# A change to a kernel

A Trainium2 kernel in raw Bass. Each change is traced through the code before it is run; then its result is given, and at the end why.

## The inputs

From the reference program:

~~~python
kernel_name = 'mk_seq_preln_d1_jaxref_r4_4bebd8'
~~~

The reference program's inputs, by name, type and shape:

~~~text
L0_attn_x: float32 [4, 2048, 256]
L0_attn_Wq: float32 [256, 128]
L0_attn_bq: float32 [128]
L0_attn_Wk: float32 [256, 128]
L0_attn_bk: float32 [128]
L0_attn_Wv: float32 [256, 128]
L0_attn_bv: float32 [128]
L0_attn_Wa: float32 [256, 1]
L0_attn_ba: float32 [1]
L0_attn_Wb: float32 [256, 1]
L0_attn_bb: float32 [1]
L0_attn_Wg: float32 [256, 128]
L0_attn_bg: float32 [128]
L0_attn_Wo: float32 [128, 256]
L0_attn_bo: float32 [256]
L0_ffn_gamma_x: float32 [256]
L0_ffn_gamma_slot: float32 [256]
L0_ffn_slot_embeds: float32 [8, 128, 256]
L0_ffn_w1: float32 [256, 1024]
L0_ffn_w2: float32 [1024, 256]
~~~

## The kernel

This version passes the check below. Parts that the changes do not touch are left out, as marked.

~~~python
import math
from contextlib import ExitStack
import concourse.bass as bass
import numpy as np
from concourse import mybir
F32 = mybir.dt.float32
F16 = mybir.dt.float16
ALU = mybir.AluOpType
ACT = mybir.ActivationFunctionType
AX = mybir.AxisListType
P = 128
B = 4
T = 2048
D = 256
C = 128
KD = D // P
NCH = T // P
KVW = 2 * C + 2
# ... lines 19 to 30 left out
WSCALE = 64.0
ESHIFT = 12 * math.log(2)
PARTS3 = ((0, 0), (0, 1), (1, 0))
BS = 16
# ... lines 35 to 41 stand in the diff
CONSTW = C_EYE + BS
def constants():
    s, t = np.arange(P)[:, None], np.arange(P)[None, :]
# ... lines 45 to 50 left out
def attention(nc, io, x1_dram, X_dram, M_dram, ident_m, ident16, seT, w1s, w2s, XT0):
    held = []
    with ExitStack() as ctx:
        def sb(name, shape, dt=F32):
            return ctx.enter_context(nc.sbuf_tensor(name, shape, dt))
# ... lines 56 to 63 left out
        wqg = sb("wqg", [P, KD, 2 * C])
        wkv2 = [sb(f"wkv_{n}", [P, KD, KVW], F16) for n in "hl"]
        wqg2 = [sb(f"wqg_{n}", [P, KD, 2 * C], F16) for n in "hl"]
        wo = sb("wo", [P, D])
        bkv = sb("bkv", [P, KVW])
        bq = sb("bq", [P, 1])
        bg = sb("bg", [P, 1])
# ... lines 71 to 86 left out
        qT = two("qT", [P, B, P])
        qTg = two("qTg", [P, B, P])
        gateT = two("gateT", [P, B, P])
        ab = sb("ab", [P, B, 2])
        db = sb("db", [P, B, P])
        junk = sb("junk", [P, B, C])
        kn2 = sb("kn2", [P, B])
        krn = sb("krn", [P, B])
        kh = two("kh", [P, B, C])
        khd = two("khd", [P, B, C])
# ... lines 97 to 108 left out
        X0 = sb("X0", [P, B, C])
        S = sb("S", [P, B, C])
        R = sb("R", [P, B, C])
        U = sb("U", [P, B, C])
# ... lines 113 to 140 left out
        bank = [ctx.enter_context(nc.psum_tensor(f"a_bank{n}", [P, 512], F32)) for n in range(8)]
        by_batch = [k[:, :].rearrange("p (b t) -> p b t", b=B) for k in bank]
# ... lines 143 to 151 left out
        (stats_ok, mv_ok, rstd_a, rstd_ok, shift_ok, xn_ok, xnT_ps, xhT_ok, xlT_ok, kv_ps, kv_ok, kn_ok,
         krn_a, krn_ok, kh_ok, ab_ok, q_ps, q_ok, gate_ps, gate_ok, alpha_ps, db_ok, gam_ok, gbc_ok, kT_ps, kT_ok,
         kk_ps, M_ok, kTg_ok, qTg_ok, khd_ok, moff_ok, xres_ok) = map(sem, (
             "stats_ok mv_ok rstd_a rstd_ok shift_ok xn_ok xnT_ps xhT_ok xlT_ok kv_ps kv_ok kn_ok "
             "krn_a krn_ok kh_ok ab_ok q_ps q_ok gate_ps gate_ok alpha_ps db_ok gam_ok gbc_ok kT_ps kT_ok "
             "kk_ps M_ok kTg_ok qTg_ok khd_ok moff_ok xres_ok").split())
        (M_out, Mrep_in, tmp_ok, col_ok, base_ok, Z0_ok, ZT_ps, ZT_ok, P1T_ps, P1T_ok, Z_ps, Z_ok) = map(sem, (
            "M_out Mrep_in tmp_ok col_ok base_ok Z0_ok ZT_ps ZT_ok P1T_ps P1T_ok Z_ps Z_ok").split())
        (kr_ps, rt_ps, X0_ok, S_ok, U_ps, U_ok, UT_ps, UT_ok, R_ps, R_ok, sc_ps, PT_ok, OT_ps, OT_ok, y_ps, x1_ok,
         x1_out, stats2_ok, mv2_ok, guard_ok, var2_ok, rvar_ok, shift2_a, shift2_ok, xf_ok, Xh_ok, Xl_ok,
         X_out) = map(sem, (
             "kr_ps rt_ps X0_ok S_ok U_ps U_ok UT_ps UT_ok R_ps R_ok sc_ps PT_ok OT_ps OT_ok y_ps x1_ok "
# ... lines 164 to 166 left out
             "ident_in XT0_in mix_in sq_ok sn_g srn_ok gxs_ok slg_ok slh_ok sll_ok "
             "w1g_ok w1h_ok w2h_ok seT_ps seT_ok").split())
        N_CONSTS = 13 * 16
# ... lines 170 to 187 stand in the diff
            return v if isinstance(v, int) else eng.snap(eng.to_reg(v))
        def x_arrived(c, q):
            return 8 * (c - q) + 16
# ... lines 191 to 193 left out
        def _(sp):
            def load(c, q):
                if later(c, 2):
                    n = value(sp, c - 1)
                    sp.wait_ge(xn_ok, n)
                    sp.wait_ge(xres_ok, n)
                sp.dma_start(x[q][:, :, :], io["L0_attn_x"][:, bass.ds(c * P, P), :].rearrange("b p d -> p b d"))\
                    .then_inc(x_in[q], 16)
            def blocks_out(c):
                sp.wait_ge(M_ok, c + 1)
                for e in range(NBK):
                    sp.dma_start(M_dram[e],
                                 M[e * BS:(e + 1) * BS, :, e * BS:(e + 1) * BS]).then_inc(M_out, 16)
            def blocks_in(c):
                out, used = value(sp, 16 * NBK * (c + 1)), value(sp, c)
                sp.wait_ge(M_out, out)
                if later(c, 1):
# ... lines 211 to 217 stand in the diff
                    .then_inc(x1_out, 16)
            def store_high(c):
                n = value(sp, c + 1)
# ... lines 221 to 235 left out
            load(0, 0)
            sp.dma_start(const[:, C_ID:C_ID + P], io["const"][:, C_ID:C_ID + P]).then_inc(ident_in, 16)
            for dst, src in (
                (wkv[:, :, 0:C], io["L0_attn_Wk"].rearrange("(k p) n -> p k n", p=P)),
                (wkv[:, :, C:2 * C], io["L0_attn_Wv"].rearrange("(k p) n -> p k n", p=P)),
                (wkv[:, :, 2 * C:2 * C + 1], io["L0_attn_Wa"].rearrange("(k p) n -> p k n", p=P)),
                (wkv[:, :, 2 * C + 1:], io["L0_attn_Wb"].rearrange("(k p) n -> p k n", p=P)),
# ... lines 243 to 246 left out
            load(1, 1)
            for dst, src in (
                (slots_in, io["L0_ffn_slot_embeds"].rearrange("e p d -> p e d")),
                (gx[:, :], bcast(io["L0_ffn_gamma_x"], D)),
                (gs[:, :], bcast(io["L0_ffn_gamma_slot"], D)),
                (gx_col[:, :], io["L0_ffn_gamma_x"].rearrange("(k p) -> p k", p=P)),
                (w1_in, io["L0_ffn_w1"].rearrange("(k p) n -> p k n", p=P)),
# ... lines 254 to 267 stand in the diff
                    store_high(i)
                if local:
# ... lines 270 to 276 stand in the diff
        def _(pool):
            pool.dma_start(bq[:, :], io["L0_attn_bq"].rearrange("(p n) -> p n", n=1),
                           allow_slow_non_contiguous=True).then_inc(cols_in, 16)
            pool.dma_start(bg[:, :], io["L0_attn_bg"].rearrange("(p n) -> p n", n=1),
# ... lines 281 to 287 left out
            def norm(c):
                n = c + 1
                pool.wait_ge(mv_ok, n)
                if later(c, 1):
                    pool.wait_ge(xn_ok, c)
                pool.tensor_tensor(rstd[:, :], mv[:, :, 1], ln_eps[:, :], ALU.add)
                pool.tensor_tensor(shift[:, :], pool_zeros[:, :], mv[:, :, 0], ALU.subtract).then_inc(rstd_a, 1)
                pool.wait_ge(rstd_a, n)
                pool.tensor_tensor(rstd[:, :], rstd[:, :], neg_half[:, :], ALU.pow).then_inc(rstd_ok, 1)
                pool.wait_ge(rstd_ok, n)
                pool.tensor_tensor(shift[:, :], shift[:, :], rstd[:, :], ALU.mult).then_inc(shift_ok, 1)
            def residual(c, q):
                pool.wait_ge(x_in[q], x_arrived(c, q))
                if isinstance(c, int) and c == 0:
                    pool.wait_ge(consts_in, N_CONSTS)
                if later(c, 2):
                    pool.wait_ge(x1_ok, c)
                pool.tensor_tensor(xres[q][:, :, :], x[q][:, :, :], over_batches(bo[:, :], D), ALU.add)\
                    .then_inc(xres_ok, 1)
            def key_norms(c):
                n = value(pool, c + 1)
                pool.wait_ge(pool_consts, 1)
                pool.wait_ge(kn_ok, n)
                pool.tensor_scalar(krn[:, :], kn2[:, :], NORM_EPS2, None, ALU.max).then_inc(krn_a, 1)
                pool.wait_ge(krn_a, n)
                pool.tensor_tensor(krn[:, :], krn[:, :], neg_half[:, :], ALU.pow).then_inc(krn_ok, 1)
            def spread_beta(c):
                pool.wait_ge(ab_ok, c + 1)
                if later(c, 1):
# ... lines 317 to 323 left out
            def decayed_queries(c, q):
                pool.wait_ge(q_ok, c + 1)
                pool.tensor_tensor(qTg[q][:, :, :], qT[q][:, :, :], gbc[q][:, :, :], ALU.mult).then_inc(qTg_ok, 1)
# ... lines 327 to 331 left out
            def spread_blocks(c, q):
                pool.wait_ge(base_ok, c + 1)
                pool.tensor_tensor(
                    Z[q][:, :, :].rearrange("p b (e t) -> p b e t", t=BS),
                    Zc[:, :, :].rearrange("p b (a t) -> p b a t", a=1).broadcast_to([P, B, NBK, BS]),
                    const[:, C_BLOCK:C_BLOCK + P].rearrange("p (a e t) -> p a e t", a=1, t=BS)
                    .broadcast_to([P, B, NBK, BS]), ALU.mult).then_inc(Z0_ok, 1)
            def output_norm(c):
                n = c + 1
                pool.wait_ge(var2_ok, n)
                pool.tensor_tensor(rvar[:, :], var2[:, :], neg_half[:, :], ALU.pow)
# ... lines 343 to 362 stand in the diff
                    cut(e, q, 1)
                    cut(e, q, 2)
                if isinstance(i, int) and i == -1:
# ... lines 366 to 369 left out
            steps(pool, step)
        @block.vector
        def _(dve):
# ... lines 373 to 377 left out
            def statistics_in(c, q, b):
                if b == 0:
                    n = value(dve, x_arrived(c, q))
                    dve.wait_ge(dve_consts, 1)
                    dve.wait_ge(x_in[q], n)
                last = dve.bn_stats(stats[:, b, :], x[q][:, b, :])
                if b == B - 1:
                    last.then_inc(stats_ok, 1)
            def moments_in(c, b):
                if b == 0:
                    n = value(dve, c + 1)
                    dve.wait_ge(dve_consts, 1)
                    dve.wait_ge(stats_ok, n)
                    if later(c, 1):
                        m = value(dve, c)
                        dve.wait_ge(dve_consts, 1)
                        dve.wait_ge(shift_ok, m)
                last = dve.bn_aggr(mv[:, b, :], stats[:, b, :])
                if b == B - 1:
                    last.then_inc(mv_ok, 1)
            def turned_low(c, h):
                dve.wait_ge(xhT_ok, 2 * c + 1 + h)
                hs = slice(2 * h, 2 * h + 2)
# ... lines 401 to 407 stand in the diff
                dve.wait_ge(alpha_ps, c + 1)
                dve.wait_ge(db_ok, c + 1)
                for b in range(B):
                    last = dve.tensor_tensor_scan(gamb[q][:, b, :], by_batch[7][:, b, :], db[:, b, :], 0.0,
                                                  ALU.mult, ALU.add)
                last.then_inc(gam_ok, 1)
            def decays_from_start(c, q):
                for b in range(B):
                    last = dve.tensor_tensor_scan(gbc[q][:, b, :], by_batch[7][:, b, :], zeros[:, :], 1.0,
                                                  ALU.mult, ALU.add)
                last.then_inc(gbc_ok, 1)
            def system(c, q):
                dve.wait_ge(gam_ok, c + 1)
                dve.wait_ge(kk_ps, c + 1)
                if later(c, 1):
                    dve.wait_ge(moff_ok, NLV * c)
                    dve.wait_ge(M_out, 16 * NBK * c)
# ... lines 425 to 431 stand in the diff
                    col = Zc[:, :, s:s + 1].broadcast_to([P, B, BS - 1 - s])
                dve.tensor_tensor(tmp[:, :, s + 1:], Mrep[:, s, :, s + 1:], col, ALU.mult).then_inc(tmp_ok, 1)
            def column(c, s):
                dve.wait_ge(tmp_ok, s + 1)
                if s == 0:
                    if later(c, 1):
# ... lines 438 to 447 left out
            def doubling(c, q, n):
                l = LEVELS[n]
                dve.wait_ge(Z_ps, NLV * c + n + 1)
                Zr = side(Z[q][:, :, :].rearrange("p b t -> p (b t)"), l, 1)
                dve.tensor_tensor(Zr, Zr, packed(bank[3][:, 0:B * P // 2], l), ALU.subtract).then_inc(Z_ok, 1)
            def right_side(c, q):
                dve.wait_ge(kr_ps, c + 1)
                dve.tensor_tensor(X0[:, :, :], kvab[q][:, :, C:2 * C], by_batch[0], ALU.subtract).then_inc(X0_ok, 1)
            def next_state(c, q, b):
                if b == 0:
                    dve.wait_ge(R_ps, c + 1)
                last = dve.scalar_tensor_tensor(R[:, b, :], R[:, b, :], gbc[q][:, b, P - 1:P], by_batch[0][:, b, :],
                                                ALU.mult, ALU.add)
                if b == B - 1:
                    last.then_inc(R_ok, 1)
            def weights(c, q):
                dve.wait_ge(sc_ps, c + 1)
                dve.tensor_tensor(PT[:, :, :], by_batch[1], gamb[q][:, :, :], ALU.mult).then_inc(PT_ok, 1)
            def gated(c, q):
                dve.wait_ge(OT_ps, c + 1)
                dve.tensor_tensor(OT[:, :, :], by_batch[2], gateT[q][:, :, :], ALU.mult).then_inc(OT_ok, 1)
            def residual(c, q):
                dve.wait_ge(xres_ok, c + 1)
                dve.wait_ge(x1_out, 16 * c + 16)
                for h in range(2):
                    hs = slice(2 * h, 2 * h + 2)
                    dve.wait_ge(y_ps, 2 * c + h + 1)
                    last = dve.tensor_tensor(x1[:, hs, :], xres[q][:, hs, :],
                                             bank[h][:, :].rearrange("p (b d) -> p b d", b=2), ALU.add)
                last.then_inc(x1_ok, 1)
# ... lines 478 to 484 left out
            def moments(c):
                n = value(dve, c + 1)
                dve.wait_ge(dve_consts, 1)
                dve.wait_ge(stats2_ok, n)
                for b in range(B):
                    last = dve.bn_aggr(mv2[:, b, :], stats2[:, b, :])
                last.then_inc(mv2_ok, 1)
                dve.wait_ge(mv2_ok, n)
                dve.tensor_scalar(guard[:, :], mv2[:, :, 1], RMS_GUARD, RMS_GUARD * LN_EPS, ALU.mult, ALU.add)\
                    .then_inc(guard_ok, 1)
# ... lines 495 to 500 left out
            def mixture_weights(step):
                if step == 1:
# ... lines 503 to 505 left out
                    for k in range(KD):
                        last = dve.tensor_scalar(w1_g[:, k, :], w1_in[:, k, :], gx_col[:, k:k + 1], WSCALE,
                                                 ALU.mult, ALU.mult)
                    last.then_inc(w1g_ok, 1)
                elif step == 2:
                    dve.tensor_scalar(w2s[:, 0, :, :], w2_in, WSCALE, None, ALU.mult).then_inc(w2h_ok, 1)
                elif step == 3:
                    dve.wait_ge(w1g_ok, 1)
                    dve.tensor_copy(w1s[:, 0, :, :], w1_g).then_inc(w1h_ok, 1)
                elif step == 4:
                    dve.wait_ge(w2h_ok, 1)
                    dve.scalar_tensor_tensor(w2s[:, 1, :, :], w2_in, WSCALE, w2s[:, 0, :, :],
                                             ALU.mult, ALU.subtract)
                elif step == 5:
# ... lines 520 to 534 left out
            def prepare():
# ... lines 536 to 540 left out
                for w, w2 in ((wkv, wkv2), (wqg, wqg2)):
                    dve.tensor_scalar(w2[0][:, :, :], w[:, :, :], WSCALE, None, ALU.mult).then_inc(dve_consts, 1)
                for n, (w, w2) in enumerate(((wkv, wkv2), (wqg, wqg2))):
# ... lines 544 to 610 stand in the diff
                    mixture_weights(4)
                if state:
# ... lines 613 to 615 left out
                if double:
                    doubling(d, r, 2)
                if first:
                    mixture_weights(5)
            steps(dve, step)
        @block.scalar
        def _(act):
            for dst, src in (
                (wqg[:, :, 0:C], io["L0_attn_Wq"].rearrange("(k p) n -> p k n", p=P)),
                (wqg[:, :, C:], io["L0_attn_Wg"].rearrange("(k p) n -> p k n", p=P)),
                (bkv[:, 0:C], bcast(io["L0_attn_bk"], C)),
                (bkv[:, C:2 * C], bcast(io["L0_attn_bv"], C)),
                (bkv[:, 2 * C:2 * C + 1], bcast(io["L0_attn_ba"], 1)),
                (bkv[:, 2 * C + 1:], bcast(io["L0_attn_bb"], 1)),
# ... lines 630 to 637 left out
            act.activation(table[:, :], zeros[:, 0:1], ACT.Sigmoid)
            def normalise(c, q):
                act.wait_ge(shift_ok, c + 1)
                for b in range(B):
                    last = act.activation(xn[:, b, :], x[q][:, b, :], ACT.Identity, bias=shift[:, b:b + 1],
                                          scale=rstd[:, b:b + 1])
                last.then_inc(xn_ok, 1)
            def turned_x(c, h):
                act.wait_ge(xnT_ps, 2 * c + 1 + h)
                act.copy(xhT[:, :, 2 * h:2 * h + 2, :], bank[5 + h][:, :].rearrange("p (k b t) -> p k b t", k=KD, b=2))\
                    .then_inc(xhT_ok, 1)
            def key_norms(c, q):
                act.wait_ge(kv_ok, B * (c + 1))
                for b in range(B):
                    last = act.activation(junk[:, b, :], kvab[q][:, b, 0:C], ACT.Square, accum_out=kn2[:, b:b + 1])
                last.then_inc(kn_ok, 1)
                if later(c, 1):
                    act.wait_ge(gam_ok, c)
# ... lines 656 to 662 stand in the diff
                for b in range(B):
                    last = act.activation(kh[q][:, b, :], kvab[q][:, b, 0:C], ACT.Identity, scale=krn[:, b:b + 1])
# ... lines 665 to 671 stand in the diff
                if later(c, 1):
                    act.wait_ge(kTg_ok, c)
                act.copy(kT[:, :, :], by_batch[5]).then_inc(kT_ok, 1)
            def decayed(c, q):
                act.wait_ge(kh_ok, c + 1)
                act.wait_ge(gam_ok, c + 1)
                for b in range(B):
                    last = act.activation(khd[q][:, b, :], kh[q][:, b, :], ACT.Identity,
                                          scale=gamb[q][:, b, P - 1:P])
                last.then_inc(khd_ok, 1)
            def turned_Z(c, n):
                l = LEVELS[n]
                act.wait_ge(ZT_ps, NLV * c + n + 1)
                act.copy(packed(ZT[:, :], l), side(bank[3][:, :], l, 0)).then_inc(ZT_ok, 1)
            def products(c, n):
                l = LEVELS[n]
                act.wait_ge(P1T_ps, NLV * c + n + 1)
                act.copy(side(P1T[:, n, :], l, 0), packed(bank[4][:, 0:B * P // 2], l)).then_inc(P1T_ok, 1)
            def turned_state(c):
                act.wait_ge(rt_ps, c + 1)
                act.copy(S[:, :, :], by_batch[1]).then_inc(S_ok, 1)
            def updates(c):
                act.wait_ge(U_ps, c + 1)
                act.copy(U[:, :, :], by_batch[2]).then_inc(U_ok, 1)
            def turned_updates(c):
                act.wait_ge(UT_ps, c + 1)
                act.copy(UT[:, :, :], by_batch[2]).then_inc(UT_ok, 1)
            def normalised(c):
                act.wait_ge(shift2_ok, c + 1)
                act.wait_ge(Xl_ok, c + 1)
                for b in range(B):
                    last = act.activation(xf[:, b, :], x1[:, b, :], ACT.Identity, bias=shift2[:, b:b + 1],
                                          scale=rvar[:, b:b + 1])
# ... lines 705 to 714 left out
            def turned_slots(es):
                for e in es:
                    act.wait_ge(seT_ps, e + 1)
# ... lines 718 to 762 stand in the diff
                    slot_norms()
            steps(act, step)
            act.wait_ge(x1_out, 16 * NCH + 16)
            act.wait_ge(X_out, 32 * NCH + 32)
        @block.tensor
        def _(pe):
# ... lines 769 to 771 left out
            def turn_x(c, h):
                pe.wait_ge(xn_ok, c + 1)
                if later(c, 1):
                    pe.wait_ge((kT_ok, M_ok)[h], c)
                for k in range(KD):
                    for b in range(2):
                        at = (k * 2 + b) * P
# ... lines 779 to 789 stand in the diff
                    for sx, sw in PARTS3:
                        last = pe.matmul(bank[KV_BANK[b]][:, 0:KVW], xT[sx][:, k, b, :], wkv2[sw][:, k, :],
# ... lines 792 to 812 stand in the diff
                    last = pe.transpose(by_batch[7][:, b, :], ab[:, b, 0:1].broadcast_to([P, P]), ident)
# ... lines 814 to 826 stand in the diff
            def turn_Z(c, q, n):
                if n == 0:
                    pe.wait_ge(Z0_ok, c + 1)
                if n > 0 or later(c, 1):
                    pe.wait_ge(Z_ok, NLV * c + n)
                for b in range(B):
                    last = pe.transpose(by_batch[3][:, b, :], Z[q][:, b, :], ident)
                last.then_inc(ZT_ps, 1)
            def products(c, q, n):
                pe.wait_ge(ZT_ok, NLV * c + n + 1)
                pe.wait_ge(moff_ok, NLV * c + n + 1)
                for b in range(B):
                    bs = slice(b * P // 2, (b + 1) * P // 2)
                    last = pe.matmul(bank[4][:, bs], moff[q][:, n, b, :], ZT[:, bs], start=True, stop=True)
                last.then_inc(P1T_ps, 1)
            def doubling(c, q, n):
                l = LEVELS[n]
                pe.wait_ge(P1T_ok, NLV * c + n + 1)
                for b in range(B):
                    last = pe.matmul(packed(bank[3][:, b * P // 2:(b + 1) * P // 2], l),
                                     P1T[:, n, b * P:(b + 1) * P], side(Z[q][:, b, :], l, 1), start=True, stop=True)
                last.then_inc(Z_ps, 1)
            def recall(c, q):
                pe.wait_ge(kTg_ok, c + 1)
                pe.wait_ge(x1_ok, c + 1)
                pe.wait_ge(R_ok, c + 1)
# ... lines 853 to 858 stand in the diff
            def updates(c, q):
                pe.wait_ge(Z_ok, NLV * (c + 1))
                pe.wait_ge(X0_ok, c + 1)
                for b in range(B):
                    last = pe.matmul(by_batch[2][:, b, :], Z[q][:, b, :], X0[:, b, :], start=True, stop=True)
                last.then_inc(U_ps, 1)
            def turn_updates(c):
                pe.wait_ge(U_ok, c + 1)
                for b in range(B):
                    last = pe.transpose(by_batch[2][:, b, :], U[:, b, :], ident)
                last.then_inc(UT_ps, 1)
            def next_state(c, q):
                pe.wait_ge(khd_ok, c + 1)
                for b in range(B):
                    last = pe.matmul(by_batch[0][:, b, :], khd[q][:, b, :], U[:, b, :], start=True, stop=True)
                last.then_inc(R_ps, 1)
            def scores(c, q):
                pe.wait_ge(UT_ok, c + 1)
                pe.wait_ge(S_ok, c + 1)
                for b in range(B):
                    last = pe.matmul(by_batch[1][:, b, :], UT[:, b, :], qT[q][:, b, :], start=True, stop=True)
                last.then_inc(sc_ps, 1)
            def heads(c, q):
                pe.wait_ge(qTg_ok, c + 1)
                pe.wait_ge(PT_ok, c + 1)
                for b in range(B):
                    pe.matmul(by_batch[2][:, b, :], S[:, b, :], qTg[q][:, b, :], start=True, stop=False)
                    last = pe.matmul(by_batch[2][:, b, :], kh[q][:, b, :], PT[:, b, :], start=False, stop=True)
                last.then_inc(OT_ps, 1)
            def outputs(c, last_one):
                pe.wait_ge(OT_ok, c + 1)
                if not last_one:
                    pe.wait_ge(R_ok, c + 2)
                for h in range(2):
                    for b in range(2):
                        last = pe.matmul(bank[h][:, b * D:(b + 1) * D], OT[:, 2 * h + b, :], wo[:, :],
                                         start=True, stop=True)
                    last.then_inc(y_ps, 1)
            def turn_slots(es):
                pe.wait_ge(sll_ok, 1)
                pe.wait_ge(dve_consts, 2)
                for e in es:
                    if e >= 4:
                        pe.wait_ge(seT_ok, e - 3)
                    half16 = bank[4 + e % 4][:, 0:256].bitcast(F16)
                    for s, part in enumerate((sp_h, sp_l)):
                        for k in range(KD):
# ... lines 906 to 912 stand in the diff
                if isinstance(i, int) and i == -2:
                    pe.wait_ge(dve_consts, 6)
# ... lines 915 to 969 stand in the diff
        work.close()
        with nc.Block() as clearing:
# ... lines 972 to 991 left out
def moe(nc, x1_dram, X_dram, ident, seT, w1s, w2s, XT, out):
    with ExitStack() as ctx:
        def sb(name, shape, dt=F32):
            return ctx.enter_context(nc.sbuf_tensor("m_" + name, shape, dt))
        def two(name, shape, dt=F32):
            return [sb(f"{name}{p}", shape, dt) for p in range(2)]
        def sem(name):
            return ctx.enter_context(nc.semaphore("m_" + name))
# ... lines 1000 to 1051 left out
        HB = NT // 2
        block = ctx.enter_context(nc.Block())
        @block.sync
        def _(sp):
# ... lines 1056 to 1062 left out
            def load_X(b):
                sp.wait_ge(pc, 1)
                with sp.Fori(0, NT) as j:
# ... lines 1066 to 1069 left out
            def results(b):
                with sp.Fori(0, HB) as h:
                    n = sp.snap(b * HB + h + 1)
# ... lines 1073 to 1082 left out
            with sp.Fori(0, B - 1) as b:
                sp.wait_ge(cT_ps, 2 * b + 2)
                load_XT(b + 1)
                done = sp.snap(sp.to_reg((2 * b + 2) * HB + 2))
                sp.wait_ge(pc, 1)
                sp.wait_ge(B_ps[1], done)
# ... lines 1089 to 1094 left out
        def _(pool):
# ... lines 1096 to 1099 left out
            pool.memset(Ph[:, :, D:], WSCALE)
            pool.memset(Pl[:, :, D:], 0.0).then_inc(pc, 1)
        @block.vector
        def _(dve):
# ... lines 1104 to 1109 left out
            with dve.Fori(0, B) as b:
                nb = dve.snap(b + 1)
# ... lines 1112 to 1163 left out
                with dve.Fori(0, NT // 4) as g:
# ... lines 1165 to 1173 left out
                with dve.Fori(0, NT // 4 - 2) as g:
# ... lines 1175 to 1181 left out
                for v in range(2):
# ... lines 1183 to 1191 left out
                    with dve.Fori(0, 2) as g:
# ... lines 1193 to 1232 left out
                with dve.Fori(0, HB - 1) as h:
# ... lines 1234 to 1239 left out
        def _(act):
# ... lines 1241 to 1244 left out
            with act.Fori(0, B) as b:
                nb = act.snap(b + 1)
                def logits_out(z, g, t):
                    n = act.snap((2 * b + z) * HB + 2 * g + t // 2 + 1)
# ... lines 1249 to 1255 left out
                def exps(v, g, t):
# ... lines 1257 to 1260 left out
                    act.activation(E[t % 4][:, :], Dm[p][:, :], ACT.Exp, bias=eshift[:, 0:1]).then_inc(E_ok[p], 1)
# ... lines 1262 to 1270 left out
                def hidden(v, f):
# ... lines 1272 to 1274 left out
                    act.activation(hf[f % 4][:, :], up[f % 2], ACT.Gelu, scale=1.0 / WSCALE)\
# ... lines 1276 to 1289 left out
                def weights(h, p):
                    n = act.snap(b * HB + h + 1)
                    act.wait_ge(pc, 1)
                    act.wait_ge(tp_ps[p], n)
                    act.activation(Ec[p][:, :], L[:, bass.ds(2 * h + p, 1), :].rearrange("q a n -> q (a n)"),
                                   ACT.Exp, bias=nrm[:, bass.ds(2 * h + p, 1)]).then_inc(Ec_ok[p], 1)
# ... lines 1296 to 1299 left out
                with act.Fori(0, NT // 4) as g:
# ... lines 1301 to 1306 left out
                with act.Fori(0, NT // 4 - 2) as g:
# ... lines 1308 to 1315 left out
                for v in range(2):
# ... lines 1317 to 1326 left out
                    with act.Fori(0, loops) as g:
# ... lines 1328 to 1345 left out
                with act.Fori(0, HB - 1) as h:
# ... lines 1347 to 1351 left out
        def _(pe):
# ... lines 1353 to 1356 left out
            with pe.Fori(0, B) as b:
                nb = pe.snap(b + 1)
# ... lines 1359 to 1386 left out
                with pe.Fori(0, NT // 4 - 1) as g:
# ... lines 1388 to 1396 left out
                with pe.Fori(0, NT // 4 - 1) as g:
# ... lines 1398 to 1419 left out
                def hidden(v):
                    s = 2 * b + v
                    pe.wait_ge(sTl_ok, s + 1)
                    for f in range(NF):
# ... lines 1424 to 1426 left out
                        for k in range(KD):
                            for sw, ss in PARTS3:
                                last = pe.matmul(up[f % 2], w1s[:, sw, k, f * P:(f + 1) * P], sT[ss][:, k, :],
# ... lines 1430 to 1432 left out
                def processed(v):
                    s = 2 * b + v
                    for q in range(QS):
                        pe.wait_ge(Pl_ok[q % 2], s * (QS // 2) + q // 2 + 1)
                        c = 0
                        for f in range(NF):
                            if q == 0:
                                pe.wait_ge(hl_ok[f % 2], s * (NF // 2) + f // 2 + 3)
                            for sh, sw in PARTS3:
                                last = pe.matmul(down[q % 2], hT[sh][:, f, q * P:(q + 1) * P], w2s[:, sw, f, :],
# ... lines 1443 to 1464 left out
                arrived = pe.snap(pe.to_reg(32 * NT * nb))
# ... lines 1466 to 1471 left out
                with pe.Fori(0, NT // 4 - 2) as g:
# ... lines 1473 to 1481 left out
                with pe.Fori(0, NT // 4 - 2) as g:
# ... lines 1483 to 1495 left out
                cut_to = pe.snap(pe.to_reg(nb * QS + 1))
# ... lines 1497 to 1499 left out
                with pe.Fori(0, HB - 1) as h:
# ... lines 1501 to 1505 left out
def build(nc, io, out):
    with ExitStack() as ctx:
        x1_dram = nc.dram_tensor("x1_dram", (B, T, D), F32, kind="Internal").ap()
        M_dram = nc.dram_tensor("M_dram", (NBK, BS, B, BS), F32, kind="Internal").ap()
        X_dram = nc.dram_tensor("X_dram", (2, B, T, D), F16, kind="Internal").ap()
        def sb(name, shape, dt=F32):
            return ctx.enter_context(nc.sbuf_tensor(name, shape, dt))
# ... lines 1513 to 1538 left out
~~~

## The check

Each version is built for the chip and then run in the instruction-level simulator with its race detector on. The run must end, and the outputs must be finite and agree with the reference within bounds. A version can fail by a data race, a semaphore race, a deadlock, NaN or inf, wrong values, a read of memory that it has not written, or a refusal by the build. The simulator fills memory that was never written with NaN and refuses most reads of bytes that still belong to an earlier tile.

## Change 1, to the kernel above

~~~diff
--- before.py
+++ after.py
@@ -35,7 +35,6 @@
 NBK = P // BS
 LEVELS = (4, 5, 6)
 NLV = len(LEVELS)
-KV_ORDER = (0, 1, 3, 2)
 KV_BANK = (7, 5, 6, 7)
 C_ID, C_BLOCK, C_MASK = 0, P, 2 * P
 C_EYE = P * (2 + NLV)
@@ -170,18 +169,17 @@
         N_MIX = 6 * 16
         work = ExitStack()
         block = work.enter_context(nc.Block())
-        KV_AT = {b: n for n, b in enumerate(KV_ORDER)}
-        def steps(eng, step, peeled=0):
-            step(-2, 0, False, False, True)
-            step(-1, 1, False, True, True)
-            looped = NCH // 2 - 1 - peeled
-            with eng.Fori(0, looped) as j:
+        def steps(eng, step):
+            step(-3, 1, False, False, False, True)
+            step(-2, 0, False, False, True, True)
+            step(-1, 1, False, True, True, True)
+            with eng.Fori(0, NCH // 2 - 2) as j:
                 for q in range(2):
-                    step(eng.snap(2 * j + q), q, True, True, True)
-            for i in range(2 * looped, NCH - 2):
-                step(i, i % 2, True, True, True)
-            step(NCH - 2, 0, True, True, False)
-            step(NCH - 1, 1, True, False, False)
+                    step(eng.snap(2 * j + q), q, True, True, True, True)
+            step(NCH - 4, 0, True, True, True, True)
+            step(NCH - 3, 1, True, True, True, False)
+            step(NCH - 2, 0, True, True, False, False)
+            step(NCH - 1, 1, True, False, False, False)
         def later(c, first):
             return not isinstance(c, int) or c >= first
         def value(eng, v):
@@ -211,7 +209,7 @@
                     sp.wait_ge(base_ok, used)
                 sp.dma_start(Mrep[:, :, :, :].rearrange("p s b t -> p (s b t)"),
                              M_dram.rearrange("e (a s) b t -> e a (s b t)", a=1).broadcast_to([NBK, BS, BS * B * BS]))\
-                    .then_inc(Mrep_in, 16 * NBK)
+                    .then_inc(Mrep_in, 16)
             def store_x1(c):
                 sp.wait_ge(x1_ok, c + 2)
                 sp.dma_start(x1_dram[:, bass.ds(c * P, P), :].rearrange("b p d -> p b d"), x1[:, :, :])\
@@ -254,14 +252,14 @@
                 (w2_in, io["L0_ffn_w2"].rearrange("(f p) n -> p f n", p=P)),
             ):
                 sp.dma_start(dst, src, allow_slow_non_contiguous=True).then_inc(mix_in, 16)
-            def step(i, q, state, double, local):
+            def step(i, q, state, double, local, norm):
                 if isinstance(i, int) and i == NCH - 1:
                     sp.wait_ge(slg_ok, 1)
                     load_XT0(0, NCH - 1)
-                if local and (not isinstance(i, int) or -1 <= i < NCH - 3):
-                    load(i + 3, 1 - q)
                 if state:
                     store_x1(i)
+                if local and (not isinstance(i, int) or i + 4 < NCH):
+                    load(i + 4, q)
                 if local:
                     blocks_out(i + 2)
                 if state:
@@ -270,7 +268,7 @@
                     blocks_in(i + 2)
                 if state:
                     store_low(i)
-            steps(sp, step, peeled=1)
+            steps(sp, step)
             load_XT0(NCH - 1, NCH)
             sp.wait_ge(XT0_in, 64)
         @block.gpsimd
@@ -343,20 +341,20 @@
                 pool.tensor_tensor(shift2[:, :], pool_zeros[:, :], mv2[:, :, 0], ALU.subtract).then_inc(shift2_a, 1)
                 pool.wait_ge(shift2_a, n)
                 pool.tensor_tensor(shift2[:, :], shift2[:, :], rvar[:, :], ALU.mult).then_inc(shift2_ok, 1)
-            def step(i, q, state, double, local):
-                c, d, e = i, i + 1, i + 2
+            def step(i, q, state, double, local, normal):
+                c, d, e, f = i, i + 1, i + 2, i + 3
                 r = 1 - q
-                if local:
-                    norm(e)
+                if normal:
+                    norm(f)
                 if double:
                     spread_blocks(d, r)
                 if local:
                     key_norms(e)
-                if state:
-                    output_norm(c)
-                if local:
                     spread_beta(e)
                     residual(e, q)
+                if state:
+                    output_norm(c)
+                if local:
                     cut(e, q, 0)
                     decayed_keys(e, q)
                     decayed_queries(e, q)
@@ -401,7 +399,7 @@
                 dve.tensor_tensor(xlT[:, :, hs, :], bank[5 + h][:, :].rearrange("p (k b t) -> p k b t", k=KD, b=2),
                                   xhT[:, :, hs, :], ALU.subtract).then_inc(xlT_ok, 1)
             def biases(c, q, b):
-                dve.wait_ge(kv_ps, B * c + KV_AT[b] + 1)
+                dve.wait_ge(kv_ps, B * c + b + 1)
                 dve.scalar_tensor_tensor(kvab[q][:, b, :], bank[KV_BANK[b]][:, 0:KVW], 1.0 / WSCALE, bkv[:, :],
                                          ALU.mult, ALU.add).then_inc(kv_ok, 1)
             def decays(c, q):
@@ -425,7 +423,7 @@
                 dve.tensor_tensor(M[:, :, :], by_batch[6], gamb[q][:, :, :], ALU.mult).then_inc(M_ok, 1)
             def product(c, s):
                 if s == 0:
-                    dve.wait_ge(Mrep_in, 16 * NBK * (c + 1))
+                    dve.wait_ge(Mrep_in, 16 * (c + 1))
                     col = const[:, C_EYE:C_EYE + 1].rearrange("p (a t) -> p a t", a=1).broadcast_to([P, B, BS - 1])
                 else:
                     dve.wait_ge(col_ok, s)
@@ -544,67 +542,72 @@
                     dve.wait_ge(dve_consts, 3 + n)
                     dve.scalar_tensor_tensor(w2[1][:, :, :], w[:, :, :], WSCALE, w2[0][:, :, :],
                                              ALU.mult, ALU.subtract).then_inc(dve_consts, 1)
-            def step(i, q, state, double, local):
-                c, d, e = i, i + 1, i + 2
+            def step(i, q, state, double, local, norm):
+                c, d, e, f = i, i + 1, i + 2, i + 3
                 r = 1 - q
                 first = isinstance(i, int) and i == -1
                 last = isinstance(i, int) and i == NCH - 2
                 ends = isinstance(i, int) and i == NCH - 1
+                if isinstance(i, int) and i == -2:
+                    prepare()
                 if state:
                     right_side(c, q)
+                if local:
+                    turned_low(e, 0)
+                    turned_low(e, 1)
                 for s in range(BS - 1):
                     if double:
                         product(d, s)
-                    if local and s < B:
-                        statistics_in(e, q, s)
-                    if state and s == 8:
+                    if norm and s < 2:
+                        statistics_in(f, r, 2 * s)
+                    if norm and 2 <= s < 4:
+                        moments_in(f, 2 * s - 4)
+                    if local and s == 4:
+                        biases(e, q, 0)
+                    if local and s == 6:
+                        biases(e, q, 1)
+                    if state and s == 10:
                         weights(c, q)
-                    if state and 9 <= s < 9 + B and not ends:
-                        next_state(c, q, s - 9)
+                    if state and s >= 12 and not ends:
+                        next_state(c, q, s - 12)
                     if double:
                         column(d, s)
-                    if local and s in (4, 5):
-                        moments_in(e, 2 * (s - 4))
-                        moments_in(e, 2 * (s - 4) + 1)
-                if state:
-                    gated(c, q)
+                    if norm and s < 2:
+                        statistics_in(f, r, 2 * s + 1)
+                    if norm and 2 <= s < 4:
+                        moments_in(f, 2 * s - 3)
+                    if local and s == 8:
+                        biases(e, q, 2)
                 if double:
                     columns_done(d)
-                if isinstance(i, int) and i == -2:
-                    prepare()
-                if local:
-                    turned_low(e, 0)
-                    turned_low(e, 1)
+                if state and not ends:
+                    next_state(c, q, B - 1)
+                if local:
+                    biases(e, q, 3)
+                if state:
+                    gated(c, q)
                 if last:
                     slots_scaled()
-                if state:
-                    residual(c, q)
-                if local:
-                    biases(e, q, KV_ORDER[0])
-                    biases(e, q, KV_ORDER[1])
                 if first:
                     mixture_weights(1)
                 if state:
+                    residual(c, q)
                     statistics(c)
-                if local:
-                    biases(e, q, KV_ORDER[2])
+                    moments(c)
                 if double:
                     doubling(d, r, 0)
-                if state:
-                    moments(c)
-                if local:
-                    biases(e, q, KV_ORDER[3])
                 if state:
                     variance(c)
                 if first:
                     mixture_weights(2)
                 if last:
                     slots_high()
+                if local:
+                    decays(e, q)
+                    system(e, q)
                 if double:
                     doubling(d, r, 1)
                 if local:
-                    decays(e, q)
-                    system(e, q)
                     decays_from_start(e, q)
                 if first:
                     mixture_weights(3)
@@ -656,7 +659,7 @@
                 act.activation(ab[:, :, :], kvab[q][:, :, 2 * C:], ACT.Sigmoid).then_inc(ab_ok, 1)
             def queries(c, q):
                 act.wait_ge(q_ps, c + 1)
-                act.activation(qT[q][:, :, :], by_batch[5], ACT.Identity, bias=bq[:, 0:1], scale=1.0 / WSCALE)\
+                act.activation(qT[q][:, :, :], by_batch[6], ACT.Identity, bias=bq[:, 0:1], scale=1.0 / WSCALE)\
                     .then_inc(q_ok, 1)
             def keys(c, q):
                 act.wait_ge(krn_ok, c + 1)
@@ -665,7 +668,7 @@
                 last.then_inc(kh_ok, 1)
             def gates(c, q):
                 act.wait_ge(gate_ps, c + 1)
-                act.activation(gateT[q][:, :, :], by_batch[6], ACT.Sigmoid, bias=bg[:, 0:1], scale=1.0 / WSCALE)\
+                act.activation(gateT[q][:, :, :], by_batch[5], ACT.Sigmoid, bias=bg[:, 0:1], scale=1.0 / WSCALE)\
                     .then_inc(gate_ok, 1)
             def turned_keys(c):
                 act.wait_ge(kT_ps, c + 1)
@@ -718,45 +721,47 @@
                     act.copy(seT[:, :, :, e * P:(e + 1) * P].rearrange("q s k n -> q (s k) n"),
                              bank[4 + e % 4][:, 0:256].bitcast(F16).rearrange("q (s n) -> q s n", n=P))\
                         .then_inc(seT_ok, 1)
-            def step(i, q, state, double, local):
-                c, d, e = i, i + 1, i + 2
+            def step(i, q, state, double, local, norm):
+                c, d, e, f = i, i + 1, i + 2, i + 3
+                r = 1 - q
                 first = isinstance(i, int) and i == -1
                 last = isinstance(i, int) and i == NCH - 1
-                if state:
+                if local:
+                    turned_x(e, 0)
+                    turned_x(e, 1)
+                if state:
+                    updates(c)
                     turned_state(c)
-                    updates(c)
                     if last:
                         turned_slots((0, 1))
                     turned_updates(c)
                     if last:
                         turned_slots((2, 3, 4, 5, 6, 7))
                 if local:
-                    normalise(e, q)
-                    turned_x(e, 0)
-                    turned_x(e, 1)
+                    key_norms(e, q)
                 if double:
                     turned_Z(d, 0)
+                if local:
+                    gates(e, q)
+                if double:
                     products(d, 0)
                 if local:
-                    key_norms(e, q)
+                    keys(e, q)
+                    queries(e, q)
+                    turned_keys(e)
                 if double:
                     turned_Z(d, 1)
-                if local:
-                    queries(e, q)
-                    keys(e, q)
-                if double:
                     products(d, 1)
                 if state:
                     normalised(c)
-                if local:
-                    gates(e, q)
-                    turned_keys(e)
                 if double:
                     turned_Z(d, 2)
                 if state:
                     high_part(c)
                 if double:
                     products(d, 2)
+                if norm:
+                    normalise(f, r)
                 if local:
                     decayed(e, q)
                 if first:
@@ -779,11 +784,11 @@
                         last = pe.transpose(bank[5 + h][:, at:at + P], xn[:, 2 * h + b, k * P:(k + 1) * P], ident)
                 last.then_inc(xnT_ps, 1)
             def keys_values(c, b):
-                pe.wait_ge(xlT_ok, 2 * c + 1 + (b // 2 if b != 1 else 0))
+                pe.wait_ge(xlT_ok, 2 * c + 1 + b // 2)
                 if b == 0 and later(c, 1):
                     pe.wait_ge(gbc_ok, c)
                 if b == 3:
-                    pe.wait_ge(kv_ok, B * c + KV_AT[0] + 1)
+                    pe.wait_ge(kv_ok, B * c + 1)
                 xT = (xhT, xlT)
                 n = 0
                 for k in range(KD):
@@ -792,21 +797,21 @@
                                          start=(n == 0), stop=(n == 3 * KD - 1))
                         n += 1
                 last.then_inc(kv_ps, 1)
-            def features(c, h, freed, done):
-                pe.wait_ge(kv_ok, B * c + KV_AT[freed] + 1)
+            def features(c, h, into, done):
+                pe.wait_ge(kv_ok, B * c + into - 3)
                 xT = (xhT, xlT)
                 n = 0
                 for k in range(KD):
                     for sx, sw in PARTS3:
-                        last = pe.matmul(bank[5 + h][:, :], wqg2[sw][:, k, h * C:(h + 1) * C],
+                        last = pe.matmul(bank[into][:, :], wqg2[sw][:, k, h * C:(h + 1) * C],
                                          xT[sx][:, k].rearrange("p b t -> p (b t)"),
                                          start=(n == 0), stop=(n == 3 * KD - 1))
                         n += 1
                 last.then_inc(done, 1)
             def queries(c):
-                features(c, 0, 1, q_ps)
+                features(c, 0, 6, q_ps)
             def gates(c):
-                features(c, 1, 2, gate_ps)
+                features(c, 1, 5, gate_ps)
             def spread_alpha(c):
                 pe.wait_ge(ab_ok, c + 1)
                 for b in range(B):
@@ -814,13 +819,13 @@
                 last.then_inc(alpha_ps, 1)
             def turn_keys(c, q):
                 pe.wait_ge(kh_ok, c + 1)
-                pe.wait_ge(q_ok, c + 1)
+                pe.wait_ge(gate_ok, c + 1)
                 for b in range(B):
                     last = pe.transpose(by_batch[5][:, b, :], kh[q][:, b, :], ident)
                 last.then_inc(kT_ps, 1)
             def system(c):
                 pe.wait_ge(kT_ok, c + 1)
-                pe.wait_ge(gate_ok, c + 1)
+                pe.wait_ge(q_ok, c + 1)
                 for b in range(B):
                     last = pe.matmul(by_batch[6][:, b, :], kT[:, b, :], kT[:, b, :], start=True, stop=True)
                 last.then_inc(kk_ps, 1)
@@ -853,6 +858,7 @@
                 for b in range(B):
                     last = pe.matmul(by_batch[0][:, b, :], kTg[q][:, b, :], R[:, b, :], start=True, stop=True)
                 last.then_inc(kr_ps, 1)
+            def turn_state(c):
                 for b in range(B):
                     last = pe.transpose(by_batch[1][:, b, :], R[:, b, :], ident)
                 last.then_inc(rt_ps, 1)
@@ -906,7 +912,7 @@
                             at = (s * KD + k) * P
                             last = pe.transpose(half16[:, at:at + P], part[:, e, k * P:(k + 1) * P], ident16[:, :])
                     last.then_inc(seT_ps, 1)
-            def step(i, q, state, double, local):
+            def step(i, q, state, double, local, norm):
                 c, d, e = i, i + 1, i + 2
                 r = 1 - q
                 last = isinstance(i, int) and i == NCH - 1
@@ -915,55 +921,56 @@
                     pe.wait_ge(consts_in, N_CONSTS)
                 if state:
                     recall(c, q)
+                if local:
+                    turn_x(e, 0)
+                    turn_x(e, 1)
+                if state:
+                    turn_state(c)
                     updates(c, q)
                     if last:
                         turn_slots((0, 1))
+                if local:
+                    keys_values(e, 0)
+                if state:
                     turn_updates(c)
                     if last:
                         turn_slots((2, 3, 4, 5))
-                    else:
-                        next_state(c, q)
+                if local:
+                    keys_values(e, 1)
+                    keys_values(e, 2)
+                if state:
                     scores(c, q)
                     if last:
                         turn_slots((6, 7))
+                    else:
+                        next_state(c, q)
+                if local:
+                    keys_values(e, 3)
+                if state:
                     heads(c, q)
                 if local:
-                    turn_x(e, 0)
-                    turn_x(e, 1)
-                if state:
-                    outputs(c, last)
-                if local:
-                    keys_values(e, KV_ORDER[0])
+                    gates(e)
                 if double:
                     turn_Z(d, r, 0)
-                if local:
-                    keys_values(e, KV_ORDER[1])
+                if state:
+                    outputs(c, last)
                 if double:
                     products(d, r, 0)
                 if local:
-                    keys_values(e, KV_ORDER[2])
+                    queries(e)
                 if double:
                     doubling(d, r, 0)
-                if local:
-                    queries(e)
-                if double:
-                    turn_Z(d, r, 1)
-                if local:
-                    keys_values(e, KV_ORDER[3])
-                if double:
-                    products(d, r, 1)
-                if local:
-                    gates(e)
-                if double:
-                    doubling(d, r, 1)
                 if local:
                     turn_keys(e, q)
                     spread_alpha(e)
                 if double:
-                    turn_Z(d, r, 2)
+                    turn_Z(d, r, 1)
                 if local:
                     system(e)
                 if double:
+                    products(d, r, 1)
+                    doubling(d, r, 1)
+                    turn_Z(d, r, 2)
                     products(d, r, 2)
                     doubling(d, r, 2)
             steps(pe, step)
~~~

### Trace

1. The hunks, in diff order.
 - `KV_ORDER` and `KV_AT` go; batch order becomes 0, 1, 2, 3 on banks 7, 5, 6, 7.
 - `steps` gains a trip at i = -3 and a flag `norm`, for chunk f = i+3.
 - sp: `Mrep_in` rises by 16 per DMA; `load(i + 4, q)` follows `store_x1`; no peeling.
 - pool: `norm(f)`, and `residual(e, q)` ahead of `output_norm(c)`.
 - dve: `biases` waits at `B * c + b + 1`, `product` at `16 * (c + 1)`; statistics and moments of f, `turned_low`, `biases`, `weights`, `next_state`, `gated` and `moments` move.
 - act: queries read bank 6 and gates bank 5; `normalise(f, r)` moves to the end, `gates(e, q)` moves early.
 - pe: `features(c, h, into, done)`, swapped waits in `turn_keys` and `system`, `turn_state` split off, new order in `step`.

2. Does the loop cover every chunk once? NCH = 16. The trips are -3, -2, -1, then 0..11 (Fori of 6 with two each), then 12, 13, 14, 15. `norm` is on for -3..12, so f = 0..15. `local` is on for -2..13, so e = 0..15. `double` covers d = 0..15 and `state` covers c = 0..15. The slots agree: at i = -3, r = 0 for f = 0. Covered.

3. Loads into x. `load(0,0)` and `load(1,1)` precede the steps. At i = -2 `load(2,0)` waits `xn_ok` 1 and `xres_ok` 1, so chunk 0 is normalised and added first. At i = 11, `load(15,1)`; at 12, 16 < 16 is false. `x_arrived(2,0)` = 32 and `x_arrived(15,1)` = 128, which is eight loads of 16. A load into a slot cannot begin until act and pool have finished there, and act's normalise follows dve's statistics through `shift_ok`. Ordered.

4. `Mrep_in`: one `dma_start` per chunk adds 16, and the wait for chunk c is 16(c+1). The Trainium skill's DMA page says all data has landed only at the full 16, and that is what is awaited. Exact.

5. xn is a single buffer. Does `normalise(f)` overwrite it under PE's transposes of e? Act ran `turned_x(e, 1)` earlier in the same step, with `act.wait_ge(xnT_ps, 2 * c + 1 + h)` = 2e+2, which covers both transposes. rstd and shift are guarded by `pool.wait_ge(xn_ok, c)` in `norm(f)`. Closed on both sides.

6. Banks 5, 6 and 7. `turn_x(e,0)` fills bank 5 after `kT_ok`, `turn_x(e,1)` bank 6 after `M_ok`. Batches 0 and 1 wait for xlT_ok 2e+1; batch 1 overwrites bank 5, whose half is then read by act and dve. Batches 2 and 3 wait for 2e+2. Gates into bank 5 wait for kv_ok 4e+2, the bias of batch 1; queries into bank 6 wait for 4e+3, the bias of batch 2. `turn_keys` waits `gate_ok` for bank 5, `system` waits `q_ok` for bank 6. Batch 3 waits kv_ok 4e+1 for bank 7, and `spread_alpha` waits `ab_ok`, which follows all four biases. Consistent.

7. Could the start hang? dve at -3 needs `dve_consts` 1, which the old code also needed before `prepare()`. At -2 `prepare()` runs first, PE passes its wait for 6, transposes chunk 0, act copies, and dve's `turned_low` proceeds. Pool's `norm(1)` needs `mv_ok` 2, which dve posts at s = 3. No cycle is visible there.

8. A middle trip, i = 4, e = 6. dve's biases at s = 4, 6, 8 follow PE's batches 0, 1, 2; `weights` at 10 follows `scores`; `next_state` at 12..14 plus the call with B-1 covers four batches. PE batch 3 precedes `heads`. Pool's `residual(6)` waits `x1_ok` 6, posted by dve `residual(4)`, which needs `outputs(4)`. That needs `turn_Z(5,0)` and so `spread_blocks(5)`, earlier on pool. Progress holds.

9. Banks 0, 1 and 2. `turn_state` uses bank 1 after `x1_ok`; `scores` waits `S_ok`; `next_state` uses bank 0 after `X0_ok` was awaited in `updates`; `outputs` waits `R_ok` c+2 and `OT_ok`. R is rewritten after `R_ps`, which follows both PE reads. mv2: dve's `moments(c)` follows `y_ps`, which follows act's step i copies, and these follow `normalised(c-1)`, which waited for pool's `shift2_ok`. Ordered.

10. Double buffers with parity q are shared by chunk c and chunk e = c+2. qT[q]: act `queries(e)` waits `q_ps`, posted after PE's `scores(c)` and `heads(c)`, and the latter waited `qTg_ok`. kvab[q]: `right_side(c)` posts `X0_ok`, which PE's `updates(c, q)` awaits before it posts the `kv_ps` that the biases await, and act's key reads are covered by `kh_ok`, which PE's `turn_keys` awaited two steps earlier. Both fine.

11. gateT[q]: does act's write for e come after dve's read for c? The reader is `dve.tensor_tensor(OT[:, :, :], by_batch[2], gateT[q][:, :, :], ALU.mult).then_inc(OT_ok, 1)`. The writer is `act.activation(gateT[q][:, :, :], by_batch[5], ACT.Sigmoid, ...)` after `act.wait_ge(gate_ps, c + 1)`. Take i = 0: reader chunk 0, writer chunk 2, both gateT[0].
 - PE posts `gate_ps` 3 from `gates(2)`, now placed after `heads(0)` and before `outputs(0)`. Its wait is kv_ok 4·2+2 = 10. `heads` posts `OT_ps`, which lets the reader start; it does not await the reader. The wait `pe.wait_ge(OT_ok, c + 1)` stands in `outputs(0)`, behind `gates(2)`.
 - Act, before its write, passes `key_norms(2)` with kv_ok 12 and gam_ok 2, then `turned_Z(1,0)` with ZT_ps 4. dve runs `biases(e, q, 3)`, which posts kv_ok 12, and only then `gated(0)`. gam_ok 2 comes from step -1.
 - `turn_Z(1,0)` on PE waits `Z0_ok` 2 and `Z_ok` 3. `Z0_ok` comes from pool after `base_ok`, for the columns that dve completes before `gated`; PE places `turn_Z` before `outputs`.

12. Is there any other path from `OT_ok` 1 to act's write? Only `outputs` awaits `OT_ok`. What follows it (`y_ps`, PE `products`, `P1T_ps`) reaches act at `products(d, 0)`, one item after `gates(e, q)`. The old order had PE's `gates(e)` behind `outputs(c)`, so `gate_ps` carried the order; the move removes it. The Trainium skill's overview states that engines run in parallel and synchronise only through semaphores. The read and the write of gateT[q] are therefore unordered, in every trip from 0 to 13.

13. The remaining early act work: `keys(e)` writes kh[q], read by PE `heads(c)`; it follows `P1T_ps`, later on PE than `heads`. That closes.

14. Weighing. Counts, banks and progress hold in the printed lines. The one fault is the write-after-read on gateT[q], first possible at i = 0. On the clock act has several activations in between, so the values may well come out right, yet no semaphore carries the order and a race detector should report it. The forecast is a data race.

Verdict before the run: it fails with a data race (chance of passing: 10 in 100).

### Result

The version failed with a data race.

~~~text
RaceCondition: Single-core race (core 0)
WRITE(gateT_0_) without proper synchronization with prior op READ(gateT_0_) which is DVE instruction #154, but this WRITE is only synchronized with DVE instructions through #153.
Prior Instruction I-878 : DVE TensorTensor wait:S[a_OT_ps]>=R[DVE_tmp_741] out=[dt.float32@OT_set:[[512, 128], [1, 512]]] in=[dt.float32@a_bank2_set:[[512, 128], [1, 512]], dt.float32@gateT_0__set:[[512, 128], [1, 512]]] op=AluOpType.mult  update:S[a_OT_ok]++1
Current Instruction I-1735 : ACT Activation wait:S[a_gate_ps]>=R[Activation_tmp_1717] out=[dt.float32@gateT_0__set:[[512, 128], [1, 512]]] in=[dt.float32@a_bank5_set:[[512, 128], [1, 512]], dt.float32@bg_set:[[1, 128], [1, 1]], 0.015625, 0] func=ActivationFunctionType.Sigmoid  update:S[a_gate_ok]++1
Prior Instruction Traceback:
  File 
~~~

## Trying a fix

Steps 11 and 12 found it: DVE instruction #154, the read of gateT_0_ that waits on a_OT_ps, has no order with the Sigmoid write that waits on a_gate_ps, synchronised only through #153. The write in gates(c, q) must await OT_ok c - 1; waiting there keeps the new PE order.

~~~diff
--- before.py
+++ after.py
@@ -668,4 +668,6 @@
                 last.then_inc(kh_ok, 1)
             def gates(c, q):
+                if later(c, 2):
+                    act.wait_ge(OT_ok, c - 1)
                 act.wait_ge(gate_ps, c + 1)
                 act.activation(gateT[q][:, :, :], by_batch[5], ACT.Sigmoid, bias=bg[:, 0:1], scale=1.0 / WSCALE)\
~~~

For chunk c, the previous reader of the slot is chunk c - 2, whose gated posts OT_ok c - 1, so the wait covers exactly that read. DVE reaches it through PE heads, which precedes gates, and through act copies earlier in the step, so no cycle appears. Chunks 0 and 1 need no wait. The remaining risk is another race or a stall in the moved work that this report hid; the printed buffers show none. Chance of passing: 80 in 100.

The patched version passed the check.

The patched version passed, so the added wait closes the race and no second fault stood behind it under this check; it was not run on a chip. The patch cures the fault and keeps the new PE order. It puts ScalarE's gate activation for chunk c+2 after VectorE's `gated(c, q)`, an order that the shared slot needs in any correct version. A wait for `OT_ok` in PE's `gates(e)` before its `gate_ps` increment would serve too, but would hold PE.

## Why change 1 failed

The deciding rule comes from the Trainium skill's overview page: engines run in parallel and synchronise only through semaphores, and unsynchronised access to one memory is a real hazard. Before the change, PE's `outputs(c, last)` stood ahead of `gates(e)`, so its `pe.wait_ge(OT_ok, c + 1)` protected the buffer through `gate_ps`. A chip could multiply chunk 0's heads by chunk 2's gates; whether timing would expose it is not run.

The trace in hindsight. Steps 11 and 12 decided it, and the run bears them out: the last VectorE work that ScalarE had awaited, through `kv_ok` 12, comes directly ahead of `gated(0, 0)`.

The failing run got past the start, as step 7 held. Step 14's remark that the values may come out right is not run. Step 12's statement that only `outputs` awaits `OT_ok` covers the printed lines; the message agrees that no other path had reached ScalarE.

To carry over. When a producer's matmul moves ahead of another PE item, list the semaphore waits in that item and check whether the producer's own increment was carrying them to a third engine. Here that means the overwrite of each double-buffered tile against its reader two chunks back.
